# A change to a kernel

A Trainium2 kernel in Tile for eight cores. Each change is traced through the code before it is run; then its result is given, and at the end why.

## The inputs

From the reference program:

~~~python
kernel_name = 'mk_xattn_ffn_d1_seqx_r8_53b102'
~~~

The reference program's inputs, by name, type and shape, before any split over the cores:

~~~text
x: bfloat16 [32, 64, 512]
ctx_4096: bfloat16 [32, 64, 512]
L0_xattn_Wq: bfloat16 [512, 64]
L0_xattn_Wk: bfloat16 [512, 64]
L0_xattn_Wv: bfloat16 [512, 64]
L0_xattn_Wo: bfloat16 [64, 512]
L0_xattn_bo: bfloat16 [64]
L0_xattn_g: bfloat16 [1, 64, 1]
L0_ffn_gamma: bfloat16 [512]
L0_ffn_beta: bfloat16 [512]
L0_ffn_w1: bfloat16 [512, 512]
L0_ffn_b1: bfloat16 [512]
L0_ffn_w3: bfloat16 [512, 512]
L0_ffn_b3: bfloat16 [512]
~~~

## The kernel

This version passes the check below. Parts that the changes do not touch are left out, as marked.

~~~python
from contextlib import ExitStack
import concourse.tile as tile
from concourse import bass, mybir
from concourse.libnrt import (
    PhysicalAddress,
    get_dma_mask_from_physical,
    logical_to_physical_core_id,
)
from concourse.masks import make_identity
FP = mybir.dt.float32
BF = mybir.dt.bfloat16
F16 = mybir.dt.float16
I32 = mybir.dt.int32
A = mybir.AluOpType
AF = mybir.ActivationFunctionType
X = mybir.AxisListType.X
ET = mybir.EngineType
ALL8 = ("core_a", "core_b", "hbm")
EPS = 1e-5
RND = 1536.0
SAFE = 1e25
GUARD = True
OPEN = "x20"
# ... lines 24 to 33 stand in the diff
        "x": (ALL8, None, None),
        "ctx_4096": (ALL8, None, None),
        "L0_ffn_w1": (ALL8, None),
        "L0_ffn_w3": (ALL8, None),
    }
class Op:
    def __init__(self, name, eng, cost, reads, writes, fn, tail, after, mode, cols, fill):
        self.name, self.eng, self.cost, self.fn = name, eng, cost, fn
        self.reads, self.writes, self.tail, self.after = reads, writes, tail, after
        self.mode, self.cols, self.fill = mode, cols, fill
# ... lines 44 to 46 left out
class PeClock:
# ... lines 48 to 51 left out
    def rate(self, tick):
        def busy(k):
            return self.count.get(k, 0.0) >= self.NEED
# ... lines 55 to 57 left out
    def run(self, t, cols, weight):
        while cols > 1e-6:
# ... lines 60 to 62 left out
            n = min(cols, max(room, 1e-3) * per_ns)
            self.count[tick] = self.count.get(tick, 0.0) + n * weight
            t += n / per_ns
            cols -= n
        return t
LATENCY = {"PE": 195.0, "DVE": 140.0, "ACT": 150.0, "Pool": 80.0}
# ... lines 69 to 74 left out
class Plan:
# ... lines 76 to 78 left out
        self.ways = {}
        self.banks = banks
    def op(self, name, eng, cost, reads, writes, fn, tail=0.0, after=(), mode=None,
           cols=0.0, fill=1.0):
# ... lines 83 to 86 left out
    def link(self):
# ... lines 88 to 100 left out
        def prio(o):
            if o.name not in seen:
                seen.add(o.name)
                cost = o.cost + o.cols / 2.4 * 1.25
# ... lines 105 to 110 left out
    def order(self, sequential=False, boost=None, given=None, filler=None):
# ... lines 112 to 120 left out
        last = {}
# ... lines 122 to 127 left out
        mode = None
        while todo:
# ... lines 130 to 155 left out
            for eng, c in per_eng.items():
                t0 = min(t for t, _, _ in c)
                pick = max(
                    (x for x in c if x[0] <= t0 + 40.0 + WAIT.get(eng, 0.0)),
                    key=lambda x: x[1].prio
# ... lines 161 to 167 left out
            if filler and o.eng == "PE" and out:
# ... lines 169 to 193 left out
                if count >= (1 if b == "late" else 3):
                    clock, mode = used, "F"
# ... lines 196 to 203 left out
            for c, ks in need.items():
                for k in ks:
                    b = min(
                        (b for b, v in bank_free[c].items() if v is not None),
                        key=lambda b: bank_free[c][b][0],
# ... lines 209 to 212 left out
            if o.eng == "PE":
                mode = o.mode
# ... lines 215 to 219 left out
            for k in dict.fromkeys(o.reads + o.writes):
                if k[0] == "@":
                    touch[k] -= 1
                    if o.end > last.get(k, (0.0, ""))[0]:
                        last[k] = (o.end, o.eng)
                    if not touch[k]:
                        bank_free[k[1]][bank_of[k]] = last[k]
# ... lines 227 to 230 left out
def kernel(tc: tile.TileContext, ins: dict, outs: list) -> None:
    nc = tc.nc
    ins = {k: v[tuple(slice(None) for _ in v.shape)] for k, v in ins.items()}
    V, S, G, T, SP = nc.vector, nc.scalar, nc.gpsimd, nc.tensor, nc.sync
    es = ExitStack()
    sb = es.enter_context(tc.tile_pool(name="sb", bufs=1))
    ps = es.enter_context(tc.tile_pool(name="ps", bufs=1, space=bass.MemoryType.PSUM))
    es.enter_context(tc.manual_schedule())
    def t(shape, dt, name):
        return sb.tile(shape, dt, name=name)
# ... lines 241 to 247 left out
    wnat = {"k": t([128, 4, 64], BF, "wk"), "q": t([128, 4, 64], BF, "wq")}
    wv = t([128, 4, 64], BF, "wv")
    wo = t([64, 512], BF, "wo")
    wrow = t([128, 512], BF, "wrow")
    gam = t([128, 512], BF, "gam")
    bet = t([128, 512], BF, "bet")
    b3b = t([128, 512], BF, "b3b")
    b1r = t([2, 512], BF, "b1r")
    bor = t([1, 2, 64], BF, "bor")
    gcol = t([128, 1], BF, "gcol")
# ... lines 258 to 269 stand in the diff
    SP.dma_start(out=x[0][:], in_=xin[0])
    SP.dma_start(out=wnat["q"][:], in_=ins["L0_xattn_Wq"].rearrange("(t p) c -> p t c", p=128))
    SP.dma_start(out=wrow[0:64, :], in_=ins["L0_ffn_w1"])
    SP.dma_start(out=wrow[64:128, :], in_=ins["L0_ffn_w3"])
    SP.dma_start(out=ctx[1][:], in_=cin[1])
    SP.dma_start(out=x[1][:], in_=xin[1])
    SP.dma_start(out=gam[:], in_=ins["L0_ffn_gamma"].unsqueeze(0).to_broadcast([128, 512]))
    SP.dma_start(out=bet[:], in_=ins["L0_ffn_beta"].unsqueeze(0).to_broadcast([128, 512]))
    SP.dma_start(out=b3b[:], in_=ins["L0_ffn_b3"].unsqueeze(0).to_broadcast([128, 512]))
    make_identity(nc, ident[:])
    G.dma_start(out=wv[:], in_=ins["L0_xattn_Wv"].rearrange("(t p) c -> p t c", p=128))
    G.dma_start(out=wo[:], in_=ins["L0_xattn_Wo"])
    G.dma_start(
        out=bor[:], in_=ins["L0_xattn_bo"].unsqueeze(0).unsqueeze(0).to_broadcast([1, 2, 64])
    )
    gin = ins["L0_xattn_g"].rearrange("a c b -> (a c) b")
    for j in range(2):
        G.dma_start(out=gcol[64 * j : 64 * j + 64, :], in_=gin)
    G.dma_start(out=b1r[:], in_=ins["L0_ffn_b1"].unsqueeze(0).to_broadcast([2, 512]))
    bones = t([128, 2], BF, "bones")
    ones = t([128, 512], BF, "ones")
    mhalf = t([128, 8], FP, "mhalf")
    least = t([128, 1], FP, "least")
    V.memset(bones[:], 0.0)
    V.memset(bones[0:64, 0:1], 1.0)
    V.memset(bones[64:128, 1:2], 1.0)
    V.memset(ones[:, 0:256], 1.0)
    V.memset(ones[:, 256:512], 1.0)
    V.memset(mhalf[:], -0.5)
    V.memset(least[:], 1e-30)
    ALL = {"p": ["b0", "b1", "b2"], "m": ["b3", "b4", "b5", "b6", "b7"]}
    P = Plan(ALL)
    state = {"plan": P, "live": {}, "bank_of": {}}
# ... lines 303 to 313 stand in the diff
        if key not in live:
            w = 512 if dt == FP else 1024
            live[key] = ps.tile([128, w], dt, name="bk", tag=state["bank_of"][key])
        return live[key]
    def bbf(key):
        return bank(key, BF)
    def b16(key):
        return bank(key, F16)
    def arrive(name, ns):
        add("ld_" + name, "dma_" + name, ns, [], [name], lambda: None)
    warm = ps.tile([128, 512], FP, name="warm", tag="b0")
    for _ in range(WARM0):
        T.matmul(warm[:, 0:128], lhsT=dum[:], rhs=dum[:], start=True, stop=True)
    V.tensor_copy(id16[:], ident[:])
    kept = {}
    def filler(b, n):
        def go():
            if b == "late":
                if b not in kept:
                    kept[b] = ps.tile([128, 512], FP, name="bk", tag="b0")
                w = kept[b]
            else:
                w = ps.tile([128, 512], FP, name="bk", tag=b)
            for _ in range(n):
                T.matmul(w[:, 0:128], lhsT=ident[:], rhs=ones[:, 0:128], start=True, stop=True)
        return go
    wT = {"k": t([128, 512], BF, "wkT"), "q": t([128, 512], BF, "wqT")}
# ... lines 341 to 343 left out
    g8 = t([128, 1], FP, "g8")
    def w_transpose(w):
        def tr(i):
            tp = bbf("@mtp" + w)
# ... lines 348 to 362 left out
                    "DVE": (198, lambda h=h: V.tensor_copy(wT[w][:, h], bbf("@mtp" + w)[:, h])),
# ... lines 364 to 367 left out
    def ctx_transpose(p):
# ... lines 369 to 377 left out
        dst = ctxT[p][:].rearrange("n t c -> n (t c)")
# ... lines 379 to 381 left out
                "DVE": (335, lambda: V.tensor_copy(dst, bbf(f"@mtpc{p}")[:, 0:512])),
# ... lines 383 to 386 left out
    def make_p():
# ... lines 388 to 401 left out
                "DVE": (198, lambda: V.tensor_copy(wo_dst, bbf("@mtpo")[:, 0:256])),
# ... lines 403 to 418 left out
        for j in range(2):
            def src(j=j):
                return bank(f"@mpp{j}")[:, 0:256].rearrange("c (t o) -> c t o", t=4)
            dst = paug[:].rearrange("c (t j) o -> c j t o", j=2)[:, j]
# ... lines 423 to 427 left out
                    "DVE": (395, lambda src=src, dst=dst: V.tensor_scalar(
                        dst, src(), 0.125, None, A.mult)),
# ... lines 430 to 434 left out
    def ffn_weights():
# ... lines 436 to 456 left out
        add_any(
            "w_dq",
            {
                n: (c, lambda e=e: e.tensor_scalar(
                    wdq[:], q16[:], sc[:, 0:1], nsc[:, 0:1], A.mult, A.add))
                for n, c, e in (("Pool", 741, G), ("DVE", 263, V))
            },
            ["w_q"], ["w_dq"],
        )
        def tr():
            tp = bbf("@mtpw")
            for c in range(4):
                T.transpose(
                    tp[:, c * 128 : c * 128 + 128], wdq[:, c * 128 : c * 128 + 128], ident[:]
                )
        add("tr_w", "PE", 0, ["w_dq"], ["@mtpw"], tr, mode="F", cols=512)
        add_any(
            "ev_w",
            {
                "ACT": (478, lambda: S.copy(wmine[:], bbf("@mtpw")[:, 0:512])),
                "DVE": (335, lambda: V.tensor_copy(wmine[:], bbf("@mtpw")[:, 0:512])),
# ... lines 478 to 480 left out
        def exchange():
            with tc.collective(
                replica_groups=[list(range(8))], shared_outs=[wall[:]], sems=1
            ) as cc:
                cc.remote_dma_broadcast_einops(
                    wall[:].rearrange("p r t o -> p r (t o)"),
                    wmine[:],
                    remote_sem=cc.sems[0],
                    repeat="R p c -> S p R c",
                )
                cc.wait_inc(cc.sems[0], 16, acquire=[wall[:]])
        add("wx", "Pool", 1500, ["wmine"], ["wall"], exchange, tail=3500)
    def act_rsqrt(dst, src, nm):
# ... lines 494 to 512 stand in the diff
        G.tensor_tensor(nm[:], mv[:, 0:1], rstd[:], A.mult)
        G.tensor_scalar(nm[:], nm[:], -1.0, None, A.mult)
# ... lines 515 to 521 stand in the diff
                xn[p][:], x[p][:], mv[:, 0:1], rstd[:, 0:1], A.subtract, A.mult)),
            "Pool": (1265, lambda: pool_norm(xn[p], x[p], mv, rstd, nm)),
        }
        add_any(f"xn{p}", ways if p == 0 else dict(reversed(ways.items())),
                [f"l{p}rs"], [f"xn{p}"])
    ek = [t([128, 4, 2, 512], BF, f"ek{p}") for p in range(2)]
    eq = [t([128, 4, 2, 512], BF, f"eq{p}") for p in range(2)]
    qs = [t([128, 4, 2, 512], BF, f"qs{p}") for p in range(2)]
    mt = [t([128, 2, 4, 64], BF, f"mt{p}") for p in range(2)]
    asb = [t([128, 512], BF, f"a{p}") for p in range(2)]
    x2 = [t([128, 512], BF, f"x2{p}") for p in range(2)]
    o = [[t([128, hi - lo], BF, f"o{p}{i}") for i, (lo, hi) in enumerate(SPLIT[p])]
         for p in range(2)]
    inv_den = [t([128, 72], BF, f"inv{p}") for p in range(2)]
    rdens = [t([128, 8], FP, f"rden{p}") for p in range(2)]
    def k_accumulate(p, ch):
        a = bank(f"@mA{p}")
        for b in range(2):
            T.matmul(
# ... lines 541 to 546 left out
    def k_den(p):
        d = bank(f"@mden{p}")
        for b in range(2):
            for c in range(4):
                for ch in range(4):
                    T.matmul(
                        d[:, b * 4 + c : b * 4 + c + 1],
                        lhsT=ek[p][:, ch, b, c * 128 : c * 128 + 128],
                        rhs=ones[:, 0:1],
# ... lines 556 to 558 left out
    def m_mm(p):
        for c in range(4):
            for j in range(2):
                for b in range(2):
                    c0 = c * 128 + 64 * j
# ... lines 564 to 580 left out
                "DVE": (658, lambda: V.tensor_copy(asb[p][:], bank(f"@mA{p}")[:])),
# ... lines 582 to 600 left out
    def k_side(p):
        for ch in range(4):
            def proj(ch=ch, i=None):
                h = slice(0, 512) if i is None else slice(256 * i, 256 * i + 256)
                for b in range(2):
                    T.matmul(
                        bank(f"@pk{p}{ch}{b}")[:, h],
                        lhsT=ctx[p][64 * b : 64 * b + 64, ch * 128 : ch * 128 + 128],
                        rhs=wT["k"][64 * b : 64 * b + 64, h],
                        start=True,
                        stop=True,
                    )
            keys = [f"@pk{p}{ch}0", f"@pk{p}{ch}1"]
# ... lines 614 to 617 left out
            else:
                add(f"pk{p}{ch}", "PE", 0, [f"ctx{p}", "wTk0", "wTk1"], keys, proj, mode="R",
                    cols=512, after=["warm1"] if p == 0 else [])
# ... lines 621 to 629 left out
    def k_side_shifted(p):
        for b in range(2):
            for c in range(4):
# ... lines 633 to 635 left out
                def proj(b=b, c=c, nm=nm):
                    T.matmul(
                        bank("@ps" + nm)[:],
                        lhsT=wT["k"][64 * b : 64 * b + 64, c * 128 : c * 128 + 128],
                        rhs=ctx[p][64 * b : 64 * b + 64, :],
                        start=True,
                        stop=True,
                    )
                def turn(b=b, c=c, nm=nm, kT=kT):
                    for ch in range(4):
                        T.transpose(
                            bbf("@mt" + nm)[:, ch * 128 : ch * 128 + 128],
                            kT[:, ch * 128 : ch * 128 + 128],
                            ident[:],
                        )
                add("sp" + nm, "PE", 1, [f"ctx{p}", "wTk0", "wTk1"], ["@ps" + nm], proj)
                add("sm" + nm, "DVE", 1, ["@ps" + nm], ["mx" + nm],
                    lambda mx=mx, nm=nm: V.tensor_reduce(
                        mx[:], bank("@ps" + nm)[:], X, A.max, negate=True))
                add("sx" + nm, "ACT", 1, ["@ps" + nm, "mx" + nm], ["kT" + nm],
                    lambda mx=mx, nm=nm, kT=kT: S.activation(
                        kT[:], bank("@ps" + nm)[:], AF.Exp, bias=mx[:, 0:1]))
                add("st" + nm, "PE", 1, ["kT" + nm], ["@mt" + nm], turn)
                add("sc" + nm, "DVE", 1, ["@mt" + nm], [f"sek{nm}"],
                    lambda b=b, c=c, nm=nm: V.tensor_copy(
                        ek[p][:, :, b, c * 128 : c * 128 + 128],
                        bbf("@mt" + nm)[:, 0:512].rearrange("n (h o) -> n h o", h=4)))
        add("sek", "none", 0, [f"sek{p}{b}{c}" for b in range(2) for c in range(4)],
            [f"ek{p}{c}{b}" for b in range(2) for c in range(4)], lambda: None)
        for ch in range(4):
            k_acc(p, ch)
        k_post(p)
    def z_mm(p, c, batches, z):
        for i, b in enumerate(batches):
            for ch in range(4):
                k = (i * 4 + ch) * 2
                T.matmul(
                    z[:, k : k + 2],
                    lhsT=eq[p][:, c, b, ch * 128 : ch * 128 + 128],
                    rhs=bones[:],
# ... lines 676 to 684 stand in the diff
                    T.transpose(
                        rb[64 * j : 64 * j + 64, c0 : c0 + 128],
# ... lines 687 to 739 stand in the diff
                qs[p][:, c].rearrange("q b n -> q (b n)"),
                eq[p][:, c].rearrange("q b n -> q (b n)"),
                bbf(f"@mrb{p}{c}")[:],
# ... lines 743 to 775 stand in the diff
                nm = f"q{p}{b}{ch}"
                mx = ts([128, 8], FP, f"qmx{ch % 2}")
                sh = ts([128, 8, 64], FP, f"sh{ch % 2}")
                qT = ts([128, 512], BF, f"qT{ch % 2}")
                def proj(b=b, ch=ch, nm=nm):
                    T.matmul(
                        bank("@ps" + nm)[:],
                        lhsT=xn[p][64 * b : 64 * b + 64, ch * 128 : ch * 128 + 128],
                        rhs=wT["q"][64 * b : 64 * b + 64, :],
                        start=True,
                        stop=True,
                    )
                def shift(nm=nm, mx=mx, sh=sh):
                    q = bank("@ps" + nm)[:].rearrange("n (h d) -> n h d", h=8)
                    V.tensor_reduce(mx[:], q, X, A.max)
                    V.tensor_tensor(
                        sh[:], q, mx[:].unsqueeze(2).to_broadcast([128, 8, 64]), A.subtract
                    )
                def turn(nm=nm, qT=qT):
                    for c in range(4):
                        T.transpose(
                            bbf("@mt" + nm)[:, c * 128 : c * 128 + 128],
                            qT[:, c * 128 : c * 128 + 128],
                            ident[:],
                        )
                add("sp" + nm, "PE", 1, [f"xn{p}", "wTq0", "wTq1"], ["@ps" + nm], proj)
                add("sm" + nm, "DVE", 1, ["@ps" + nm], ["sh" + nm], shift)
                add("sx" + nm, "ACT", 1, ["sh" + nm], ["qT" + nm],
                    lambda sh=sh, qT=qT: S.activation(
                        qT[:], sh[:].rearrange("n h d -> n (h d)"), AF.Exp))
                add("st" + nm, "PE", 1, ["qT" + nm], ["@mt" + nm], turn)
                add("sc" + nm, "DVE", 1, ["@mt" + nm], ["seq" + nm],
                    lambda b=b, ch=ch, nm=nm: V.tensor_copy(
                        eq[p][:, :, b, ch * 128 : ch * 128 + 128],
                        bbf("@mt" + nm)[:, 0:512].rearrange("o (c n) -> o c n", c=4)))
        add("seq", "none", 0, [f"seqq{p}{b}{c}" for b in range(2) for c in range(4)],
# ... lines 812 to 879 stand in the diff
        q16 = t([128, 512], F16, f"{nm}q{s}")
        qT = t([128, 512], BF, f"{nm}T{s}")
        if isinstance(skey, str):
            add(nm + "am", "DVE", 603, [skey], [nm + "am"],
                lambda: V.tensor_reduce(am[:], src[:], X, A.max, apply_absolute_value=True))
        else:
            am2 = t([128, 2], FP, f"{nm}am2{s}")
            for i in range(2):
                add(f"{nm}am{i}", "DVE", 335, [skey[i]], [f"{nm}am{i}"],
                    lambda i=i: V.tensor_reduce(
                        am2[:, i : i + 1], src[:, 256 * i : 256 * i + 256], X, A.max,
                        apply_absolute_value=True))
            first = order2.get(nm, 0)
# ... lines 893 to 895 left out
        def smalls():
            if isinstance(skey, str):
                V.tensor_scalar(sc[:], am[:], 1.0 / 127.0, 1e-8, A.mult, A.max)
            else:
                V.tensor_scalar(sc[:], am2[:, 1 - first : 2 - first], am[:, 0:1], 1.0 / 127.0,
                                A.max, A.mult)
            V.reciprocal(inv[:], sc[:])
# ... lines 903 to 905 left out
        add(nm + "q", "DVE", 263, [nm + "sc"], [nm + "q"],
            lambda: V.tensor_scalar(q16[:], src[:], inv[:, 0:1], RND, A.mult, A.add))
        def tr():
            tp = b16("@mt" + nm)
            for c in range(4):
                T.transpose(
                    tp[:, c * 128 : c * 128 + 128], q16[:, c * 128 : c * 128 + 128], id16[:]
                )
        add(nm + "tr", "PE", 0, [nm + "q"], ["@mt" + nm], tr, mode="F", cols=512)
        add_any(
            nm + "ev",
            {
                "DVE": (331, lambda: V.tensor_scalar(
                    qT[:], b16("@mt" + nm)[:, 0:512], RND, 127.0, A.subtract, A.min)),
                "ACT": (478, lambda: S.activation(
                    qT[:], b16("@mt" + nm)[:, 0:512], AF.Copy, bias=-RND)),
            },
            ["@mt" + nm], [nm + "T"],
        )
        return sc, inv, qT
    def mm_half(acc, qT, i):
        for c in range(4):
            T.matmul(
                acc[:, 0:256].rearrange("q (r o) -> q r o", r=4),
                lhsT=qT[:, c * 128 : c * 128 + 128],
                rhs=wall[:, 4 * i : 4 * i + 4, c, 0:64],
                start=False,
                stop=c == 3,
            )
    def ffn(p, sfx, quick):
        s = f"{p}{sfx}"
# ... lines 937 to 950 stand in the diff
                lambda: V.scalar_tensor_tensor(
                    y[:], x2[p][:], mv[:, 0:1], gam[:], A.subtract, A.mult))
            add(f"h{p}", "DVE", 663, [f"y{p}", f"f{s}rs", "bet"], [f"h{p}"],
                lambda: V.scalar_tensor_tensor(
                    h[:], y[:], rstd[:, 0:1], bet[:], A.mult, A.add))
        else:
            nm = t([128, 1], FP, "fnm" + s)
            add_any(
                f"y{p}",
                {
                    "Pool": (1265, lambda: pool_norm(y, x2[p], mv, rstd, nm)),
                    "DVE": (323, lambda: V.tensor_scalar(
                        y[:], x2[p][:], mv[:, 0:1], rstd[:, 0:1], A.subtract, A.mult)),
                },
                [f"f{s}rs"], [f"y{p}"],
            )
            add_any(
                f"yg{p}",
                {n: (c, lambda e=e: e.tensor_tensor(yg[:], y[:], gam[:], A.mult))
# ... lines 970 to 972 left out
            add_any(
# ... lines 974 to 978 left out
        sc, inv, hT = quantise(h, f"h{p}", f"h{p}", s, quick)
        def hilo():
            G.tensor_copy(hl[:, 0:1], inv[:])
            G.tensor_tensor(hl[:, 1:2], inv[:], hl[:, 0:1], A.subtract)
        add(f"hl{p}", "Pool", 400, [f"h{p}sc"], [f"hl{p}"], hilo)
# ... lines 984 to 989 left out
                "DVE": (135, lambda: V.tensor_copy(hlT[:], bbf(f"@mhl{p}")[0:2, 0:128])),
# ... lines 991 to 1002 left out
        add(f"mb{p}", "PE", 0, [f"hlT{p}", "b1r"], [f"@mac{p}0", f"@mac{p}1"], b1_mm,
            mode="B", cols=512, fill=0.02)
        for i in range(2):
            h0 = slice(256 * i, 256 * i + 256)
            add(f"mm1{p}{i}", "PE", 0, [f"h{p}T", "wall"], [f"@mac{p}{i}"],
                lambda i=i: mm_half(bank(f"@mac{p}{i}"), hT, i), mode="F", cols=1024)
            add(f"ge{p}{i}", "ACT", 358, [f"@mac{p}{i}"], [f"ge{p}{i}"],
                lambda i=i, h0=h0: S.activation(
                    ge[:, h0], bank(f"@mac{p}{i}")[:, 0:256], AF.Gelu, scale=sc[:, 0:1]),
                after=["t_gelu"])
        sc2, _, gT = quantise(ge, [f"ge{p}0", f"ge{p}1"], f"g{p}", s, True)
        for i, (lo, hi) in enumerate(SPLIT[p]):
# ... lines 1015 to 1024 left out
            add(f"mm2{p}{i}", "PE", 0, [f"g{p}T", "wall"], [f"@mad{p}{i}"], mm2,
                mode="F", cols=4 * (hi - lo))
# ... lines 1027 to 1053 left out
        state.update(plan=slow, live={}, bank_of={})
# ... lines 1055 to 1064 left out
        for one in seq:
# ... lines 1066 to 1080 left out
    def send_all(cc, pieces):
        for arm in tc.SwitchCoreId([ET.Pool, ET.SP]):
# ... lines 1083 to 1085 left out
            for k, (p, i) in enumerate(pieces):
# ... lines 1087 to 1091 left out
                dst = recv[p][i]
                sem = cc.sems[k]
                if me:
                    cc.remote_dma(
                        dst[:, me - 1, :],
# ... lines 1097 to 1102 left out
                else:
                    total = sum(bin(m).count("1") for m in masks[1:])
                    cc.wait_inc(sem, total, acquire=[dst[:]])
                    SP.dma_start(out=orow[p, :, 1:8, lo:hi], in_=dst[:])
    for nm, ns in (
        ("wk", 2365), ("ctx0", 2900), ("x0", 3300), ("wq", 3830), ("wrow", 4400),
        ("ctx1", 4800), ("x1", 5520), ("wv", 4500), ("wo", 5000), ("bor", 5500),
        ("gcol", 6500), ("b1r", 7000), ("gam", 5600), ("bet", 6000), ("b3b", 6400),
    ):
        arrive(nm, ns)
    add("g8", "DVE", 60, ["gcol"], ["g8"],
        lambda: V.tensor_scalar(g8[:], gcol[:], 8.0, None, A.mult))
    w_transpose("k")
    ctx_transpose(0)
    def keep_warm():
        for _ in range(3):
            T.matmul(warm[:, 0:128], lhsT=dum[:], rhs=dum[:], start=True, stop=True)
    add("warm1", "PE", 0, ["ctx0"], [], keep_warm, mode="F", cols=384, after=["tr_c0"])
    w_transpose("q")
    ln_x(0)
    ffn_weights()
    make_p()
    k_side(0)
    q_side(0)
    range_check(0)
    ctx_transpose(1)
    ln_x(1)
    k_side(1)
    attn_out(0, "", False)
    q_side(1)
    add("t_sqrt", "ACT", 1283, ["eq131"], [],
        lambda: S.preload_act_table(AF.Abs_reciprocal_sqrt),
        after=["l0rs", "l1rs", "f0rs", "rn0"])
    attn_out(1, "", True)
# ... lines 1137 to 1143 stand in the diff
    state["bank_of"] = got
    users = {}
    for k, one in enumerate(seq):
        for key in one.reads + one.writes:
            if key[0] == "@":
                users[key] = k
    gather = None
    for one in seq:
        one.fn()
        if one.name == OPEN:
            gather = es.enter_context(tc.collective(
                replica_groups=[list(range(8))],
                shared_outs=[r[:] for rs in recv for r in rs],
                sems=len(SPLIT[0]) + len(SPLIT[1]),
# ... lines 1158 to 1164 left out
    send_all(gather, [(p, i) for p in range(2) for i in sorted(
        range(len(SPLIT[p])), key=lambda i: made.index(f"o{p}{i}"))])
    es.close()
~~~

## The check

Each version is built for the chip and then run in the instruction-level simulator with its race detector on. The run must end, and the outputs must be finite and agree with the reference within bounds. A version can fail by a data race, a semaphore race, a deadlock, NaN or inf, wrong values, a read of memory that it has not written, or a refusal by the build. The simulator fills memory that was never written with NaN and refuses most reads of bytes that still belong to an earlier tile. Tile gives a tile its slot at its first write; tiles of one tag take their slots in the order in which the code first writes them, while other ready work may be reordered; a deadlock over slots is found when the kernel is built.

## Change 1, to the kernel above

~~~diff
--- before.py
+++ after.py
@@ -24,10 +24,44 @@
 WARM0 = 18
 PHASE = 1723.0
 WAIT = {}
-SPLIT = [[(0, 256), (256, 512)], [(0, 128), (128, 256), (256, 512)]]
-CHOICE = {"rn0": "ACT", "l0rs": "ACT"}
+SPLIT = [[(0, 256), (256, 512)], [(0, 256), (256, 512)]]
+CHOICE = {
+    "ev_A0": "ACT",
+    "ev_A1": "ACT",
+    "ev_c0": "ACT",
+    "ev_c1": "DVE",
+    "ev_p0": "DVE",
+    "ev_p1": "DVE",
+    "ev_w": "DVE",
+    "ev_wk0": "ACT",
+    "ev_wk1": "DVE",
+    "ev_wo": "DVE",
+    "ev_wq0": "DVE",
+    "ev_wq1": "DVE",
+    "f0rs": "ACT",
+    "g0ev": "ACT",
+    "g1ev": "DVE",
+    "h0": "Pool",
+    "h0ev": "ACT",
+    "h1ev": "DVE",
+    "hle0": "ACT",
+    "hle1": "DVE",
+    "l0rs": "Pool",
+    "l1rs": "Pool",
+    "rn0": "ACT",
+    "tg0": "DVE",
+    "tg1": "ACT",
+    "w_dq": "Pool",
+    "w_q": "DVE",
+    "x2b0": "Pool",
+    "x2b1": "Pool",
+    "xn0": "DVE",
+    "xn1": "Pool",
+    "y0": "DVE",
+    "yg0": "DVE",
+}
 ORDER = """
-ld_wk tr_wk0 tr_wk1 ev_wk0 ev_wk1 ld_ctx0 tr_c0 ld_x0 l0st ld_wq warm1 pk01 xk010 xk011 tr_wq0 tr_wq1 ld_wrow ev_c0 l0ag ev_wq0 ev_wq1 ld_ctx1 ld_x1 l0rs xn0 pk000 pk001 ld_wv tr_c1 xk001 ld_wo l1st pq00 w_am w_sc ld_bor tr_wo ld_gcol l1ag xk000 A00 A01 xq001 ld_b1r ld_gam ld_bet pq03 ev_wo mm_p xq000 z00 xq031 ld_b3b xq030 pq01 xq011 w_q ev_c1 xq010 r00 rb00 z03 pk02 r03 rb03 ev_p1 xk020 ev_p0 xk021 g8 pk03 xk030 Fb0 qs00 xk031 w_dq l1rs z01 tr_w r01 pq02 ev_w A02 qs03 A03 xq020 xq021 ev_A0 rb01 pk11 xk111 qs01 z02 den0 rden0 xn1 pq11 r02 xk110 M0 xq111 rb02 xq110 pk10 xk100 wx mt01 xk101 mt00 F00 F01 qs02 F02 F03 sq0 pq12 A10 xq120 A11 xq121 z11 ck0 n20 ss0 pq10 z12 xq101 r11 rb11 tg0 xq100 r12 qs11 rb12 pk12 xk121 xk120 rn0 z10 bn0 r10 pk13 xk130 rb10 u0 x20 f0st f0ag qs10 xk131 A12 pq13 A13 qs12 den1 rden1 xq130 z130 r130 f0rs y0 ev_A1 M1 mt11 xq131 t_sqrt z131 Fb1 rb130 r131 rb131 r13 mt10 F10 F11 F12 yg0 qs130 qs131 F13 sq1 ck1 cs n21 ss1 tg1 h0 rn1 t_gelu h0am bn1 u1 h0sc hl0 hlt0 hle0 mb0 x21 f1st x2b0 f1ag h0q y1 h0tr f1rs h1 h0ev mm100 ge00 h1am h1sc hl1 h1q mm101 ge01 g0am0 g0am1 g0am h1tr h1ev hlt1 g0sc g0q hle1 mb1 mm111 cf g0tr g0ev ge11 g1am1 mm110 ge10 g1am0 mm200 o00 g1am g1sc g1q mm201 o01 x2b1 g1tr g1ev mm210 mm211 o10 mm212 o11 o12
+ld_wk tr_wk0 tr_wk1 ev_wk1 ev_wk0 ld_ctx0 tr_c0 warm1 ev_c0 pk01 ld_x0 l0st l0ag ld_wq xk011 xk010 tr_wq0 tr_wq1 ev_wq0 ev_wq1 l0rs xn0 pk000 pk001 xk001 xk000 ld_wrow ld_ctx1 tr_c1 ld_x1 w_am l1st ev_c1 l1ag l1rs ld_wv ld_wo tr_wo xn1 pq00 xq001 xq000 A00 A01 pq03 xq030 ev_wo xq031 z00 r00 mm_p ev_p0 ev_p1 pq01 xq010 xq011 rb00 w_sc w_q z03 pk02 xk020 xk021 z01 r03 rb03 qs00 qs03 pk03 xk031 xk030 ld_bor Fb0 A02 pq02 xq020 r01 rb01 qs01 A03 xq021 ev_A0 pk11 xk111 xk110 den0 rden0 z02 r02 w_dq pq11 xq111 M0 mt01 mt00 xq110 ld_gcol rb02 qs02 g8 pk10 xk101 xk100 F00 F01 F02 F03 sq0 pq12 xq121 xq120 z11 ck0 tr_w r11 n20 ss0 rn0 A10 tg0 ev_w wx pq10 xq101 xq100 rb11 qs11 bn0 u0 x20 pk12 xk121 xk120 A11 z12 r12 z10 pk13 xk131 xk130 rb12 r10 f0st f0ag f0rs A12 ld_b1r ld_gam qs12 y0 yg0 pq13 xq130 rb10 A13 qs10 z130 r130 den1 rden1 xq131 z131 ev_A1 r131 r13 t_sqrt M1 mt10 mt11 ld_bet rb130 ld_b3b x2b0 rb131 qs130 qs131 h0 h0am h0sc Fb1 F10 F11 F12 F130 F131 sq10 sq11 n210 n211 ss10 ss11 tg10 tg11 ck1 cs hl0 hlt0 rn10 rn11 bn10 bn11 hle0 h0q h0tr h0ev mb0 u10 u11 x210 x211 cf f1st0 f1st1 f1ag mm100 t_gelu mm101 ge01 ge00 f1rs y1 h1 g0am0 h1am h1sc hl1 hlt1 g0am1 g0am h1q h1tr g0sc hle1 mb1 g0q g0tr g0ev h1ev mm111 ge11 g1am1 g1am mm110 ge10 g1am0 x2b1 mm200 o00 mm201 g1sc g1q g1tr o01 g1ev mm210 o10 mm211 o11
 """.split()
 def input_shard_spec():
     return {
@@ -258,12 +292,9 @@
     ident = t([128, 128], BF, "ident")
     id16 = t([128, 128], F16, "id16")
     dum = t([128, 128], BF, "dum")
-    tiny = t([128, 4], FP, "tiny")
-    dummy = t([128, 4], FP, "dummy")
     xin = ins["x"].rearrange("(p b) c n -> p (b c) n", p=2)
     cin = ins["ctx_4096"].rearrange("(p b) c n -> p (b c) n", p=2)
     V.memset(dum[:], 0.25)
-    V.memset(tiny[:], 1.0)
     S.preload_act_table_set("natural_log_exp_and_others")
     SP.dma_start(out=wnat["k"][:], in_=ins["L0_xattn_Wk"].rearrange("(t p) c -> p t c", p=128))
     SP.dma_start(out=ctx[0][:], in_=cin[0])
@@ -303,11 +334,13 @@
     def add(*a, **k):
         state["plan"].op(*a, **k)
     def add_any(name, ways, reads, writes, **k):
-        eng = CHOICE.get(name) if state["plan"] is P else None
-        if eng is None:
-            eng = next(iter(ways))
-        cost, fn = ways[eng]
-        add(name, eng, cost, reads, writes, fn, **k)
+        way = CHOICE.get(name) if state["plan"] is P else None
+        if way is None:
+            way = next(iter(ways))
+        cost, fn = ways[way]
+        if "." in way:
+            k["mode"] = way.split(".")[1]
+        add(name, way.split(".")[0], cost, reads, writes, fn, **k)
         state["plan"].ways[name] = {e: c for e, (c, _) in ways.items()}
     def bank(key, dt=FP):
         live = state["live"]
@@ -494,19 +527,24 @@
         ln = t([128, src.shape[1]], FP, nm + "ln")
         S.activation(ln[:], src[:], AF.Ln)
         S.activation(dst[:], ln[:], AF.Exp, scale=-0.5)
-    def ln_stats(src, key, nm, scale, bias, before_gelu=True):
-        st = t([128, 6], FP, nm + "st")
+    def ln_stats(src, keys, nm, scale, bias, before_gelu=True):
+        m = len(keys)
+        st = t([128, m, 6], FP, nm + "st")
         mv = t([128, 2], FP, nm + "mv")
         ve = t([128, 1], FP, nm + "ve")
         rstd = t([128, 1], FP, nm + "rs")
-        add(nm + "st", "DVE", 602, [key], [nm + "st"], lambda: V.bn_stats(st[:], src[:]))
+        parts = [nm + "st"] if m == 1 else [f"{nm}st{i}" for i in range(m)]
+        for i, (part, key) in enumerate(zip(parts, keys)):
+            cols = slice(512 // m * i, 512 // m * (i + 1))
+            add(part, "DVE", 602 if m == 1 else 335, [key], [part],
+                lambda i=i, cols=cols: V.bn_stats(st[:, i], src[:, cols]))
         def rest():
             V.bn_aggr(mv[:], st[:])
             V.tensor_scalar(ve[:], mv[:, 1:2], scale, bias, A.mult, A.add)
-        add(nm + "ag", "DVE", 272, [nm + "st"], [nm + "ve"], rest)
+        add(nm + "ag", "DVE", 272, parts, [nm + "ve"], rest)
         ways = {"Pool": (505, lambda: G.tensor_tensor(rstd[:], ve[:], mhalf[:, 0:1], A.pow))}
         if before_gelu:
-            ways["ACT"] = (245, lambda: act_rsqrt(rstd, ve, nm))
+            ways["ACT"] = (335, lambda: act_rsqrt(rstd, ve, nm))
         add_any(nm + "rs", ways, [nm + "ve"], [nm + "rs"])
         return mv, rstd
     def pool_norm(dst, src, mv, rstd, nm):
@@ -515,7 +553,7 @@
         G.tensor_scalar(dst[:], src[:], rstd[:, 0:1], nm[:, 0:1], A.mult, A.add)
     xn = [t([128, 512], BF, f"xn{p}") for p in range(2)]
     def ln_x(p):
-        mv, rstd = ln_stats(x[p], f"x{p}", f"l{p}", 1.0, EPS)
+        mv, rstd = ln_stats(x[p], [f"x{p}"], f"l{p}", 1.0, EPS)
         nm = t([128, 1], FP, f"nm{p}")
         ways = {
             "DVE": (323, lambda: V.tensor_scalar(
@@ -676,9 +714,16 @@
                     start=True,
                     stop=True,
                 )
-    def bc_mm(p, c, r, batches, rb):
+    def spread(out, cols):
+        T.transpose(out, cols.unsqueeze(2).to_broadcast([128, 2, 64]), ident[:])
+    def bc_mm(p, c, r, batches, rb, whole=False):
         for i, b in enumerate(batches):
             for ch in range(4):
+                if whole:
+                    k = (b * 4 + ch) * 2
+                    c0 = i * 512 + ch * 128
+                    spread(rb[:, c0 : c0 + 128], r[:, k : k + 2])
+                    continue
                 for j in range(2):
                     k = (b * 4 + ch) * 2 + j
                     c0 = i * 512 + ch * 128
@@ -687,53 +732,96 @@
                         r[:, k : k + 1].to_broadcast([128, 64]),
                         ident[:],
                     )
-    def f_bias(p):
-        T.matmul(
-            bank(f"@mF{p}")[:],
-            lhsT=bor[:].rearrange("a j o -> a (j o)"),
-            rhs=ones[0:1, :],
-            start=True,
-            stop=False,
-        )
-    def f_mm(p, c):
-        f = bank(f"@mF{p}")
-        for b in range(2):
+    HALF = [slice(0, 256), slice(256, 512)]
+    def f_banks(p, split):
+        if split:
+            return [(f"@mF{p}{h}", HALF[h]) for h in range(2)]
+        return [(f"@mF{p}", slice(0, 512))]
+    def f_bias(p, split):
+        for key, cols in f_banks(p, split):
+            w = cols.stop - cols.start
             T.matmul(
-                f[64 * b : 64 * b + 64, :],
-                lhsT=mt[p][:, b, c, :],
-                rhs=qs[p][:, c, b, :],
-                start=False,
-                stop=c == 3,
+                bank(key)[:, 0:w],
+                lhsT=bor[:].rearrange("a j o -> a (j o)"),
+                rhs=ones[0:1, 0:w],
+                start=True,
+                stop=False,
             )
-    def q_post(p, c, halves=False):
+    def f_mm(p, c, banks):
+        for key, cols in banks:
+            for b in range(2):
+                T.matmul(
+                    bank(key)[64 * b : 64 * b + 64, 0 : cols.stop - cols.start],
+                    lhsT=mt[p][:, b, c, :],
+                    rhs=qs[p][:, c, b, cols],
+                    start=False,
+                    stop=c == 3,
+                )
+    def q_post_last(p):
+        c = 3
+        r = inv_den[p][:, 16 * c : 16 * c + 16].rearrange("n (b k) -> n b k", b=2)
+        for h in range(2):
+            n = f"{p}{c}{h}"
+            r_h = r[:, :, 4 * h : 4 * h + 4]
+            def z_half(h=h, n=n):
+                for b in range(2):
+                    for ch in range(2):
+                        k = (b * 2 + ch) * 2
+                        c0 = 256 * h + 128 * ch
+                        T.matmul(
+                            bank("@mz" + n)[:, k : k + 2],
+                            lhsT=eq[p][:, c, b, c0 : c0 + 128],
+                            rhs=bones[:],
+                            start=True,
+                            stop=True,
+                        )
+            def recip_half(n=n, r_h=r_h):
+                with nc.allow_low_precision("softmax denominators in bf16"):
+                    V.reciprocal(
+                        r_h, bank("@mz" + n)[:, 0:8].rearrange("n (b k) -> n b k", b=2))
+            def bc_half(whole, n=n, r_h=r_h):
+                rb = bbf("@mrb" + n)
+                for b in range(2):
+                    for ch in range(2):
+                        c0 = 256 * b + 128 * ch
+                        if whole:
+                            spread(rb[:, c0 : c0 + 128], r_h[:, b, 2 * ch : 2 * ch + 2])
+                            continue
+                        for j in range(2):
+                            T.transpose(
+                                rb[64 * j : 64 * j + 64, c0 : c0 + 128],
+                                r_h[:, b, 2 * ch + j : 2 * ch + j + 1].to_broadcast([128, 64]),
+                                ident[:],
+                            )
+            add("z" + n, "PE", 76, ["eq" + n], ["@mz" + n], z_half, mode="F", cols=0)
+            add("r" + n, "DVE", 110, ["@mz" + n], ["r" + n], recip_half)
+            add_any(
+                "rb" + n,
+                {"PE." + m: (0, lambda m=m, f=bc_half: f(m == "F")) for m in "CF"},
+                ["r" + n], ["@mrb" + n], cols=512)
+            add("qs" + n, "DVE", 340, ["@mrb" + n], ["qs" + n],
+                lambda h=h, n=n: V.tensor_tensor(
+                    qs[p][:, c, :, HALF[h]], eq[p][:, c, :, HALF[h]],
+                    bbf("@mrb" + n)[:, 0:512].rearrange("q (b n) -> q b n", b=2), A.mult))
+            add("F" + n, "PE", 0, ["qs" + n, f"mt{p}0", f"mt{p}1"], [f"@mF{p}{h}"],
+                lambda h=h: f_mm(p, c, [(f"@mF{p}{h}", HALF[h])]), mode="C", cols=256)
+        add(f"r{p}{c}", "none", 0, [f"r{p}{c}0", f"r{p}{c}1"], [f"r{p}{c}"], lambda: None)
+    def q_post(p, c, split=False):
+        if split and c == 3:
+            q_post_last(p)
+            return
         r = inv_den[p][:, 16 * c : 16 * c + 16]
         def recip():
             with nc.allow_low_precision("softmax denominators in bf16"):
                 V.reciprocal(r, bank(f"@mz{p}{c}")[:, 0:16])
-        if halves:
-            for b in range(2):
-                n = f"{p}{c}{b}"
-                def recip_half(b=b, n=n):
-                    with nc.allow_low_precision("softmax denominators in bf16"):
-                        V.reciprocal(r[:, 8 * b : 8 * b + 8], bank("@mz" + n)[:, 0:8])
-                add("z" + n, "PE", 76, ["eq" + n], ["@mz" + n],
-                    lambda b=b, n=n: z_mm(p, c, (b,), bank("@mz" + n)), mode="F", cols=0)
-                add("r" + n, "DVE", 110, ["@mz" + n], ["r" + n], recip_half)
-                add("rb" + n, "PE", 0, ["r" + n], ["@mrb" + n],
-                    lambda b=b, n=n: bc_mm(p, c, r, (b,), bbf("@mrb" + n)),
-                    mode="C", cols=512)
-                add("qs" + n, "DVE", 331, ["@mrb" + n], ["qs" + n],
-                    lambda b=b, n=n: V.tensor_tensor(
-                        qs[p][:, c, b], eq[p][:, c, b], bbf("@mrb" + n)[:, 0:512], A.mult))
-            add(f"r{p}{c}", "none", 0, [f"r{p}{c}0", f"r{p}{c}1"], [f"r{p}{c}"], lambda: None)
-            add(f"F{p}{c}", "PE", 0, [f"qs{p}{c}0", f"qs{p}{c}1", f"mt{p}0", f"mt{p}1"],
-                [f"@mF{p}"], lambda: f_mm(p, c), mode="C", cols=512)
-            return
         add(f"z{p}{c}", "PE", 176, [f"eq{p}{c}0", f"eq{p}{c}1"], [f"@mz{p}{c}"],
             lambda: z_mm(p, c, (0, 1), bank(f"@mz{p}{c}")), mode="F", cols=0)
         add(f"r{p}{c}", "DVE", 170, [f"@mz{p}{c}"], [f"r{p}{c}"], recip)
-        add(f"rb{p}{c}", "PE", 0, [f"r{p}{c}"], [f"@mrb{p}{c}"],
-            lambda: bc_mm(p, c, r, (0, 1), bbf(f"@mrb{p}{c}")), mode="C", cols=1024)
+        add_any(
+            f"rb{p}{c}",
+            {"PE." + m: (0, lambda m=m: bc_mm(p, c, r, (0, 1), bbf(f"@mrb{p}{c}"), m == "F"))
+             for m in "CF"},
+            [f"r{p}{c}"], [f"@mrb{p}{c}"], cols=1024)
         add(
             f"qs{p}{c}", "DVE", 602, [f"@mrb{p}{c}"], [f"qs{p}{c}"],
             lambda: V.tensor_tensor(
@@ -743,33 +831,41 @@
                 A.mult,
             ),
         )
+        banks = f_banks(p, split)
         if c == 0:
-            add(f"Fb{p}", "PE", 0, ["bor"], [f"@mF{p}"], lambda: f_bias(p), mode="B", cols=512, fill=0.01,
-                after=[f"rb{p}0"])
+            add(f"Fb{p}", "PE", 0, ["bor"], [k for k, _ in banks], lambda: f_bias(p, split),
+                mode="B", cols=512, fill=0.01, after=[f"rb{p}0"])
         add(f"F{p}{c}", "PE", 0, [f"qs{p}{c}", f"mt{p}0", f"mt{p}1"],
-            [f"@mF{p}"], lambda: f_mm(p, c), mode="C", cols=512)
+            [k for k, _ in banks], lambda: f_mm(p, c, banks), mode="C", cols=512)
     def q_side(p):
+        split = p == 1
         for c in range(4):
-            def proj(c=c):
-                for b in range(2):
-                    T.matmul(
-                        bank(f"@pq{p}{c}{b}")[:],
-                        lhsT=wT["q"][64 * b : 64 * b + 64, c * 128 : c * 128 + 128],
-                        rhs=xn[p][64 * b : 64 * b + 64, :],
-                        start=True,
-                        stop=True,
-                    )
+            last = split and c == 3
+            def proj(c=c, last=last):
+                for h in range(2 if last else 1):
+                    for b in range(2):
+                        cols = HALF[h] if last else slice(0, 512)
+                        dst = bank(f"@pq{p}{c}{h}")[:, HALF[b]] if last else bank(f"@pq{p}{c}{b}")
+                        T.matmul(
+                            dst if last else dst[:],
+                            lhsT=wT["q"][64 * b : 64 * b + 64, c * 128 : c * 128 + 128],
+                            rhs=xn[p][64 * b : 64 * b + 64, cols],
+                            start=True,
+                            stop=True,
+                        )
             add(f"pq{p}{c}", "PE", 0, [f"xn{p}", "wTq0", "wTq1"],
                 [f"@pq{p}{c}0", f"@pq{p}{c}1"], proj, mode="R", cols=512,
                 after=["warm1"] if p == 0 else [])
-            for b in range(2):
-                add(
-                    f"xq{p}{c}{b}", "ACT", 480, [f"@pq{p}{c}{b}"], [f"eq{p}{c}{b}"],
-                    lambda c=c, b=b: S.activation(
-                        eq[p][:, c, b], bank(f"@pq{p}{c}{b}")[:], AF.Exp
-                    ),
-                )
-            q_post(p, c, p == 1 and c == 3)
+            for i in range(2):
+                def ex(c=c, i=i, last=last):
+                    src = bank(f"@pq{p}{c}{i}")[:]
+                    if last:
+                        S.activation(
+                            eq[p][:, c, :, HALF[i]], src.rearrange("q (b n) -> q b n", b=2), AF.Exp)
+                    else:
+                        S.activation(eq[p][:, c, i], src, AF.Exp)
+                add(f"xq{p}{c}{i}", "ACT", 480, [f"@pq{p}{c}{i}"], [f"eq{p}{c}{i}"], ex)
+            q_post(p, c, split)
     def q_side_shifted(p):
         for b in range(2):
             for ch in range(4):
@@ -812,68 +908,84 @@
             [f"eq{p}{c}{b}" for b in range(2) for c in range(4)], lambda: None)
         for c in range(4):
             q_post(p, c)
-    def attn_out(p, sfx, quick):
+    def attn_out(p, sfx, split):
         s = f"{p}{sfx}"
         sq = t([128, 512], BF, "sq" + s)
         tg = t([128, 512], BF, "tg" + s)
         ss = t([128, 8], FP, "ss" + s)
         rn = t([128, 8], BF, "rn" + s)
         u = t([128, 512], BF, "u" + s)
-        add(f"sq{p}", "ACT", 478, [f"@mF{p}"], [f"sq{p}"],
-            lambda: S.activation(sq[:], bank(f"@mF{p}")[:], AF.Square))
-        add_any(
-            f"tg{p}",
-            {
-                "ACT": (571, lambda: S.activation(
-                    tg[:], bank(f"@mF{p}")[:], AF.Copy, scale=g8[:, 0:1])),
-                "DVE": (658, lambda: V.tensor_scalar(
-                    tg[:], bank(f"@mF{p}")[:], g8[:, 0:1], None, A.mult)),
-            },
-            [f"@mF{p}", "g8"], [f"tg{p}"], after=[f"sq{p}"],
-        )
-        def n2():
-            n = bank(f"@mn{p}")
-            for ch in range(4):
-                T.matmul(
-                    n[:, 2 * ch : 2 * ch + 2],
-                    lhsT=sq[:, ch * 128 : ch * 128 + 128],
-                    rhs=bones[:],
-                    start=True,
-                    stop=True,
+        for h, (f_key, cols) in enumerate(f_banks(p, split)):
+            n = f"{p}{h}" if split else f"{p}"
+            w = cols.stop - cols.start
+            k = slice(cols.start // 64, cols.stop // 64)
+            def f(f_key=f_key, w=w):
+                return bank(f_key)[:, 0:w]
+            add(f"sq{n}", "ACT", 264 if split else 478, [f_key], [f"sq{n}"],
+                lambda f=f, cols=cols: S.activation(sq[:, cols], f(), AF.Square))
+            add_any(
+                f"tg{n}",
+                {
+                    "ACT": (357 if split else 571, lambda f=f, cols=cols: S.activation(
+                        tg[:, cols], f(), AF.Copy, scale=g8[:, 0:1])),
+                    "DVE": (395 if split else 658, lambda f=f, cols=cols: V.tensor_scalar(
+                        tg[:, cols], f(), g8[:, 0:1], None, A.mult)),
+                },
+                [f_key, "g8"], [f"tg{n}"], after=[f"sq{n}"],
+            )
+            def n2(n=n, cols=cols, w=w):
+                for i in range(w // 128):
+                    c0 = cols.start + 128 * i
+                    T.matmul(
+                        bank(f"@mn{n}")[:, 2 * i : 2 * i + 2],
+                        lhsT=sq[:, c0 : c0 + 128],
+                        rhs=bones[:],
+                        start=True,
+                        stop=True,
+                    )
+            add(f"n2{n}", "PE", 40 if split else 80, [f"sq{n}"], [f"@mn{n}"], n2, mode="F", cols=0)
+            if not split:
+                add(f"ss{n}", "DVE", 100, [f"@mn{n}"], [f"ss{n}"],
+                    lambda n=n: V.tensor_scalar(
+                        ss[:], bank(f"@mn{n}")[:, 0:8], 1e-24, None, A.max))
+                add_any(
+                    f"rn{n}",
+                    {
+                        "Pool": (1619, lambda: G.tensor_tensor(rn[:], ss[:], mhalf[:], A.pow)),
+                        "ACT": (335, lambda: act_rsqrt(rn, ss, "rn" + s)),
+                    },
+                    [f"ss{n}"], [f"rn{n}"],
                 )
-        add(f"n2{p}", "PE", 80, [f"sq{p}"], [f"@mn{p}"], n2, mode="F", cols=0)
-        if not quick:
-            add(f"ss{p}", "DVE", 100, [f"@mn{p}"], [f"ss{p}"],
-                lambda: V.tensor_scalar(ss[:], bank(f"@mn{p}")[:, 0:8], 1e-24, None, A.max))
-            add_any(
-                f"rn{p}",
-                {
-                    "Pool": (1619, lambda: G.tensor_tensor(rn[:], ss[:], mhalf[:], A.pow)),
-                    "ACT": (245, lambda: act_rsqrt(rn, ss, "rn" + s)),
-                },
-                [f"ss{p}"], [f"rn{p}"],
-            )
-        else:
-            add(f"ss{p}", "ACT", 60, [f"@mn{p}"], [f"ss{p}"],
-                lambda: S.activation(
-                    ss[:], bank(f"@mn{p}")[:, 0:8], AF.Abs_reciprocal_sqrt, bias=least[:, 0:1]),
-                after=["t_sqrt"])
-            add(f"rn{p}", "DVE", 73, [f"ss{p}"], [f"rn{p}"],
-                lambda: V.tensor_scalar(rn[:], ss[:], 1e12, None, A.min))
-        def bc():
-            rb = bbf(f"@mrn{p}")
-            for ch in range(4):
-                for b in range(2):
-                    T.transpose(
-                        rb[64 * b : 64 * b + 64, ch * 128 : ch * 128 + 128],
-                        rn[:, 2 * ch + b : 2 * ch + b + 1].to_broadcast([128, 64]),
-                        ident[:],
-                    )
-        add(f"bn{p}", "PE", 0, [f"rn{p}"], [f"@mrn{p}"], bc, mode="C", cols=512)
-        add(f"u{p}", "DVE", 335, [f"@mrn{p}", f"tg{p}"], [f"u{p}"],
-            lambda: V.tensor_tensor(u[:], tg[:], bbf(f"@mrn{p}")[:, 0:512], A.mult))
-        add(f"x2{p}", "DVE", 335, [f"u{p}"], [f"x2{p}"],
-            lambda: V.tensor_tensor(x2[p][:], u[:], x[p][:], A.add))
+            else:
+                add(f"ss{n}", "ACT", 151, [f"@mn{n}"], [f"ss{n}"],
+                    lambda n=n, k=k: S.activation(
+                        ss[:, k], bank(f"@mn{n}")[:, 0:4], AF.Abs_reciprocal_sqrt,
+                        bias=least[:, 0:1]),
+                    after=["t_sqrt"])
+                add(f"rn{n}", "DVE", 73, [f"ss{n}"], [f"rn{n}"],
+                    lambda k=k: V.tensor_scalar(rn[:, k], ss[:, k], 1e12, None, A.min))
+            def bc(whole, n=n, k=k, w=w):
+                rb = bbf(f"@mrn{n}")
+                for i in range(w // 128):
+                    a = k.start + 2 * i
+                    if whole:
+                        spread(rb[:, i * 128 : i * 128 + 128], rn[:, a : a + 2])
+                        continue
+                    for b in range(2):
+                        T.transpose(
+                            rb[64 * b : 64 * b + 64, i * 128 : i * 128 + 128],
+                            rn[:, a + b : a + b + 1].to_broadcast([128, 64]),
+                            ident[:],
+                        )
+            add_any(f"bn{n}", {"PE." + m: (0, lambda m=m, bc=bc: bc(m == "F")) for m in "CF"},
+                    [f"rn{n}"], [f"@mrn{n}"], cols=w)
+            cost = 202 if split else 335
+            add(f"u{n}", "DVE", cost, [f"@mrn{n}", f"tg{n}"], [f"u{n}"],
+                lambda n=n, cols=cols, w=w: V.tensor_tensor(
+                    u[:, cols], tg[:, cols], bbf(f"@mrn{n}")[:, 0:w], A.mult))
+            add(f"x2{n}", "DVE", cost, [f"u{n}"], [f"x2{n}"],
+                lambda cols=cols: V.tensor_tensor(
+                    x2[p][:, cols], u[:, cols], x[p][:, cols], A.add))
     order2 = {"g0": 0, "g1": 1}
     def quantise(src, skey, nm, s, quick):
         am, sc, inv = (t([128, 1], FP, f"{nm}{n}{s}") for n in ("am", "sc", "inv"))
@@ -937,14 +1049,15 @@
         y, yg, h, ge, x2b = (t([128, 512], BF, n + s) for n in ("y", "yg", "h", "ge", "x2b"))
         hl = t([128, 2], BF, "hl" + s)
         hlT = t([2, 128], BF, "hlT" + s)
+        x2_keys = [f"x2{p}0", f"x2{p}1"] if quick else [f"x2{p}"]
         mv, rstd = ln_stats(
-            x2[p], f"x2{p}", f"f{s}", 1.0 + EPS, EPS * EPS, not quick)
+            x2[p], x2_keys, f"f{s}", 1.0 + EPS, EPS * EPS, not quick)
         both = (("Pool", 1105, G), ("DVE", 335, V))
         add_any(
             f"x2b{p}",
             {n: (c, lambda e=e: e.tensor_tensor(x2b[:], x2[p][:], b3b[:], A.add))
              for n, c, e in both},
-            [f"x2{p}", "b3b"], [f"x2b{p}"], after=[f"f{s}rs"],
+            x2_keys + ["b3b"], [f"x2b{p}"], after=[f"f{s}rs"],
         )
         if quick:
             add(f"y{p}", "DVE", 663, [f"f{s}ve", "gam"], [f"y{p}"],
@@ -1137,7 +1250,7 @@
     range_check(1)
     range_flag()
     add("t_gelu", "ACT", 1283, [], [],
-        lambda: S.preload_act_table(AF.Gelu), after=["ss1"])
+        lambda: S.preload_act_table(AF.Gelu), after=["ss10", "ss11"])
     ffn(0, "", False)
     ffn(1, "", True)
     seq, got = P.order(given=ORDER, filler=filler)
~~~

### Trace

1. Diff in order.
 - Constants: `SPLIT[1]` becomes two 256-column pieces; `CHOICE` grows; `ORDER` is rewritten.
 - `tiny` and `dummy` are removed.
 - `add_any` accepts ways such as "PE.C".
 - `ln_stats` takes a list of keys, with `st` of shape [128, m, 6].
 - `spread` and `whole` are added to `bc_mm`.
 - `f_bias`/`f_mm` may use two PSUM banks, `@mF10` and `@mF11`.
 - `q_post_last(1)` halves columns rather than batches for c=3.
 - `q_side` gives `@pq130`/`@pq131` a new layout.
 - `attn_out` splits p=1 into `n`=10, 11.
 - `ffn` uses `x2_keys`; `t_gelu` follows `ss10`, `ss11`.

2. `SPLIT`: do semaphores and pieces agree? `sems=len(SPLIT[0]) + len(SPLIT[1])` gives 4, and `send_all` iterates over (p, i) from `range(len(SPLIT[p]))`, 4 pieces. `o` tiles are built from `SPLIT[p]`, and `ORDER` holds `mm210 o10 mm211 o11` and no `mm212`. Consistent.

3. `tiny`, `dummy`: no printed line reads them. A use in left-out lines cannot be judged.

4. `add_any`: which rb and bn forms run? `CHOICE` has no `rb*` or `bn*` key, so `next(iter(ways))` is "PE.C". Then `way.split(".")[0]` is PE, the mode is C, and `m == "F"` is False. `spread` is never issued in the printed plan, so the legality of its stationary operand with a step of 0 does not come up. `tg10` and `tg11` also miss `CHOICE` and take "ACT", a Copy with `scale=g8[:, 0:1]`, an SBUF [128,1] operand, legal.

5. `ln_stats`: for p=1, m=2. Trip 0 writes `st[:, 0]` from columns 0:256, trip 1 `st[:, 1]` from 256:512. `bn_aggr(mv[:], st[:])` waits on both parts. Equal counts keep the mean and variance right. For m=1, `st[:, 0]` is the whole tile. The first read follows the writes.

6. Activation tables. ACT work between `t_sqrt` and `t_gelu` in `ORDER`: `sq10 sq11 ss10 ss11 tg10 tg11`, `hle0`, `h0ev`. Those are Square, Copy and the inverse root. The Ln/Exp users `l0rs l1rs f0rs rn0` either run on Pool or precede `t_sqrt`; `xq130` and `xq131` precede it too. `f1rs` has `before_gelu` False, hence Pool. `least` bounds the argument from below, and the min with 1e12 follows. No table fault.

7. F for p=1. `f_bias` opens each bank with `start=True, stop=False` over 256 columns and 128 partitions. Then `F10`, `F11`, `F12` accumulate in both banks, and `F13h` adds c=3 to bank h, `rhs=qs[p][:, c, b, cols]`, width 256. The two b writes go to partitions 0:64 and 64:128 with K=128. Those are column tiles, which the Trainium skill's page on PSUM allows in one bank. Each group has one start, so no bit is cleared mid-group.

8. `q_post_last` indices. h=0: z columns k=(b*2+ch)*2 cover 0..7; `r_h = r[:, :, 0:4]`, [128,2,4], receives the [128,2,4] view. h=1, b=1, ch=1: k=6, which lands in r column 8+4+2=14, equal to the old (1*4+3)*2=14. `rb` column 256+128=384, and the product reads `(b n)` with n=256. Values agree. `inv_den` is fully written before `r13`.

9. `attn_out`, h=1: `k` = 4:8; n2 writes `@mn11` columns 0:4; `ss[:, 4:8]` reads 0:4. `bc` i=1: a=6, `rn` columns 6 and 7, output columns 128:256; `u` reads 0:256. Good. PSUM count near `mb0`: `@mac00`, `@mac01`, `@mrn10`, `@mrn11` and `@mck` live, all 5 of the 5 "m" banks. Near `n211`: `@mF10`, `@mF11`, `@mn10`, `@mn11`, 4 of the 5. No shortage is seen.

10. `q_side` for p=1, c=3: where do the four matmuls write? Earlier code: `bank(f"@pq{p}{c}{b}")`, so b=0 and b=1 had separate banks. Now `dst = bank(f"@pq{p}{c}{h}")[:, HALF[b]]`.
 Trips: (h=0,b=0) rows 0:64, bank `@pq130` columns 0:256. (h=0,b=1) rows 64:128, same bank `@pq130`, columns 256:512. (h=1,b=0) rows 0:64, `@pq131` columns 0:256. (h=1,b=1) rows 64:128, `@pq131` columns 256:512.
 The operands `lhsT=wT["q"][64 * b : 64 * b + 64, ...]` and `rhs=xn[p][64 * b : 64 * b + 64, cols]` have K=64 and start at partition 0 or 64, hence two different row tiles.

11. Does anything order those two writes? They are adjacent on TensorE, with no other instruction between except weight loads. The Trainium skill's tensor engine page says matmuls in different row groups run concurrently, starting about 4 ns apart; 256 columns stream for over 100 ns, so they overlap. Program order only fixes start and end order.
 The PSUM page states that different row tiles may not access one bank at the same time, that software must ensure it, and that two such writes into one bank and quadrant raise a collision at 4 or more fp32 columns. Disjoint columns do not help, since the quadrants are the same four. Tile adds only queue order between two TensorE instructions, so no wait separates the pair.

12. Do other row-tiled matmuls share the hazard? `k_side` uses `@pk{p}{ch}{b}`, one bank per row tile; `q_side` with c<3 uses `@pq{p}{c}{b}` likewise. So the separation held there and is broken only for c=3, p=1.

13. Could the layout be consistent in values? `src.rearrange("q (b n) -> q b n", b=2)` into `eq[p][:, c, :, HALF[i]]` matches the layout, so with sequential execution the values are right. The second `start=True` clears only bits, and nothing accumulates in those banks. The remaining question is solely the simultaneous bank access.

14. Weighing: indices, bank count, tables and semaphores close on the printed lines. Step 11's pair, in both `@pq130` and `@pq131`, is unordered on every schedule that issues `pq13`, and would be met in the run rather than the build. The forecast is a PSUM bank conflict between two row tiles in `pq13`; a pass remains possible if the check does not model two TensorE writes as conflicting.

Verdict before the run: it fails with a data race (chance of passing: 29 in 100).

### Result

The version failed with a data race.

~~~text
concourse.bass_interp.WorkerRaceCondition: Worker process crashed during simulation: 1 (exit code 1), 2 (exit code 1), 3 (exit code 1), 4 (exit code 1), 5 (exit code 1), 6 (exit code 1), 7 (exit code 1), 8 (exit code 1)
Worker 1 raised bass_rust.PsumBankConflict: PSUM bank conflict (core 0): PE WRITE(bk_768) and the earlier PE WRITE(bk_768) both use PSUM bank 3, partitions 0-31, and nothing orders them: the earlier instruction is PE instruction #674 and engine PE is only synchronized with PE instructions through #616. PSUM collision: two Tensor Engine matmuls from different row tiles (stationary operands at SBUF partitions 0 and 64, tiling mode 64x128) write the same PSUM bank quadrant (partitions 0-127 and 0-127) without ordering. The PE array runs different row tiles of one tiling mode concurrently; on trn2 [cut]
Prior Instruction I-769 :  PE Matmult out=[dt.float32@bk_768_set:[[512, 128], [1, 256]]] in=[dt.bfloat16@xn1_184_set:[[512, 64], [1, 256]], dt.bfloat16@wqT_175_set+384:[[512, 64], [1, 128]]] start_tensor_calc=True stop_tensor_calc=True tile_size=(64, 128) tile_position=(0, 0) ldweights=False  layer=timed_kernel
Current Instruction I-770 :  PE Matmult out=[dt.float32@bk_768_set+256:[[512, 128], [1, 256]]] in=[dt.bfloat16@xn1_184_set+32768:[[512, 64], [1, 256]], dt.bfloat16@wqT_175_set+33152:[[512, 64], [1, 128]]] start_tensor_calc=True stop_tensor_calc=True tile_size=(64, 128) tile_position=(64, 0) ldweights=False  update:S[PE_88]+=4 layer=timed_kernel
Prior Instruction Traceback:
File "kernel.py", line 1265, in kernel
one.fn()
File "kernel.py", line 849, in proj
T.matmul(
~~~

## Trying a fix

Steps 10 and 11 already found it: instructions I-769 and I-770, from `proj`, write `bk_768` at columns 0 and 256 from row tiles (0, 0) and (64, 0). A repair must return one bank per `b` while `xq130` and `xq131` still cover column halves.

~~~diff
--- before.py
+++ after.py
@@ -846,5 +846,5 @@
                     for b in range(2):
                         cols = HALF[h] if last else slice(0, 512)
-                        dst = bank(f"@pq{p}{c}{h}")[:, HALF[b]] if last else bank(f"@pq{p}{c}{b}")
+                        dst = bank(f"@pq{p}{c}{b}")[:, HALF[h]] if last else bank(f"@pq{p}{c}{b}")
                         T.matmul(
                             dst if last else dst[:],
@@ -859,11 +859,15 @@
             for i in range(2):
                 def ex(c=c, i=i, last=last):
-                    src = bank(f"@pq{p}{c}{i}")[:]
                     if last:
-                        S.activation(
-                            eq[p][:, c, :, HALF[i]], src.rearrange("q (b n) -> q b n", b=2), AF.Exp)
+                        for b in range(2):
+                            S.activation(
+                                eq[p][:, c, b, HALF[i]],
+                                bank(f"@pq{p}{c}{b}")[:, HALF[i]],
+                                AF.Exp,
+                            )
                     else:
-                        S.activation(eq[p][:, c, i], src, AF.Exp)
-                add(f"xq{p}{c}{i}", "ACT", 480, [f"@pq{p}{c}{i}"], [f"eq{p}{c}{i}"], ex)
+                        S.activation(eq[p][:, c, i], bank(f"@pq{p}{c}{i}")[:], AF.Exp)
+                keys = [f"@pq{p}{c}{b}" for b in range(2)] if last else [f"@pq{p}{c}{i}"]
+                add(f"xq{p}{c}{i}", "ACT", 528 if last else 480, keys, [f"eq{p}{c}{i}"], ex)
             q_post(p, c, split)
     def q_side_shifted(p):
~~~

Each bank now receives one row tile only, and each exponential step reads its half from both banks, with both keys declared. `@pq130` lives until `xq131`, but no later printed operation in `ORDER` claims a "p" bank. The values are unchanged. The risk lies in the left-out planner lines, where fillers are placed by the changed times and bank releases, and in a second fault hidden behind the crash. Both seem moderate. Chance of passing: 82 in 100.

The patched version passed the check.

The run confirms that one bank per row tile removes the conflict; the patched version was not run on a chip. The patch cures the fault and keeps the halves. It gives up starting `xq130` before the h=1 matmuls, and holds `@pq130` until `xq131`. "A repair must return one bank per `b`" is too strong: an enforced wait between the row tiles would also separate them.

## Why change 1 failed

The rule that decides the case stands on the Trainium skill's PSUM page: different row tiles may not write one bank and quadrant at once, and software has to see to it. Before the change, the destination `bank(f"@pq{p}{c}{b}")` gave each row tile its own bank. A chip would be harmed too: that page measured error 1004 for such writes at 4 or more fp32 columns. This kernel was not run on a chip.

The trace in hindsight. The forecast was right, and steps 10 and 11 decided it. Step 8's "`inv_den` is fully written before `r13`" goes beyond the print: the four c writes fill 4 × 16 = 64 of 72 columns, and the writer of the other 8 is left out. Step 5's "for p=1, m=2" holds only for the `ln_stats` call in `ffn`: `ln_x(1)` passes one key, so m is 1 there. Step 3 rested openly on left-out lines. Step 6's list of ACT work passes over entries such as `M1`, `mt10`, `mt11`, `ck1`, `cs` and `cf`, whose engines are not printed, and the ACT form of `hle0`, which it counts as a Copy, is not printed either. The doubt in step 14, whether the check models two TensorE writes as conflicting, is settled: it does. The conflict in `@pq131` followed from the same lines but was not reached; the patched version, which gives each row tile its own bank, passed.

To carry over. When a change regroups the outputs of matmuls whose operands start at different SBUF partitions (here 0 and 64), list which row tiles write each PSUM bank and quadrant. Disjoint columns and TensorE queue order do not separate two row tiles of one tiling mode in one bank and quadrant.
